# Attention part: regrouping which semaphores carry the cross-attention weight load and the attention-mask conversion

A Trainium2 kernel in raw Bass, reviewed for correctness before it was run.

## The reference

~~~python
import numpy as np
import jax
import jax.numpy as jnp
def _softmax(x, axis=-1):
    return jax.nn.softmax(x, axis=axis)
def _gelu(x):
    return jax.nn.gelu(x, approximate=True)
def _silu(x):
    return jax.nn.silu(x)
def _sigmoid(x):
    return jax.nn.sigmoid(x)
def _layernorm(x, axis=-1, eps=1e-05):
    m = jnp.mean(x, axis=axis, keepdims=True)
    v = jnp.var(x, axis=axis, keepdims=True)
    return (x - m) / jnp.sqrt(v + eps)
def _scatter_add(tgt, idx, src, axis=0):
    return tgt.at[idx].add(src)
def _segment_sum(src, seg, n):
    return jax.ops.segment_sum(src, seg, n)
kernel_name = 'mk_decoder_preln_d1_seqx_r4_b09eec'
def setup_inputs(seed: int=0):
    np.random.seed(seed)
    _w = jnp.asarray
    def _rec_inputs():
        import jax
        import jax.numpy as jnp
        _rk = jax.random.key(seed)
        x = 0.5 + 0.2887 * jax.random.normal(jax.random.fold_in(_rk, 1), (4, 512, 512), jnp.float32)
        _lenS = 512 - jax.random.randint(jax.random.fold_in(_rk, 7), (4,), 0, max(1, 512 // 4) + 1, jnp.int32)
        _lenS2 = 512 - jax.random.randint(jax.random.fold_in(_rk, 8), (4,), 0, max(1, 512 // 4) + 1, jnp.int32)
        _ctx_512P = jax.random.normal(jax.random.fold_in(_rk, 11), (4, 16, 128), jnp.float32)
        _ctx_512c = jax.random.dirichlet(jax.random.fold_in(_rk, 511), 0.3 * jnp.ones((16,), jnp.float32), (4, 512))
        _ctx_512t = jnp.einsum('bsk,bkd->bsd', _ctx_512c, _ctx_512P)
        _ctx_512t = _ctx_512t * jax.lax.rsqrt(jnp.mean(jnp.square(_ctx_512t)) + 1e-12) * 0.953939
        ctx_512 = 7.22013e-05 + 1.00017 * (_ctx_512t + 0.3 * jax.random.normal(jax.random.fold_in(_rk, 611), (4, 512, 128), jnp.float32))
        _validS = jnp.arange(512)[None, :] < _lenS[:, None]
        _validS2 = jnp.arange(512)[None, :] < _lenS2[:, None]
        _causal = jnp.tril(jnp.ones((512, 512), dtype=bool))
        mask_SxS2_bk1 = jnp.broadcast_to(_validS2[0:1, :], (512, 512))
        mask_BxS2_bf0 = jnp.logical_not(jnp.ones((4, 512), dtype=bool))
        return (x, ctx_512, mask_SxS2_bk1, mask_BxS2_bf0)
    x, ctx_512, mask_SxS2_bk1, mask_BxS2_bf0 = _rec_inputs()
    def _L0_attn_setup():
        import jax, jax.numpy as jnp
        import numpy as np
        import math
        N_EMBD = 512
        N_HEADS = 16
        HEAD_DIM = N_EMBD // N_HEADS
        CTX = 512
        def alibi_bias(seq_len: int, n_heads: int) -> jnp.ndarray:
            i = jnp.arange(seq_len)[:, None]
            j = jnp.arange(seq_len)[None, :]
            pos = jnp.where(j <= i, (j - i).astype(jnp.float32), 0.0)
            slopes = 2.0 ** (-8.0 / jnp.arange(1, n_heads + 1, dtype=jnp.float32))
            return slopes[:, None, None] * pos[None, :, :]
        def causal_mask(seq_len: int) -> jnp.ndarray:
            i = jnp.arange(seq_len)[:, None]
            j = jnp.arange(seq_len)[None, :]
            return jnp.where(j > i, -jnp.inf, 0.0).astype(jnp.float32)
        key = jax.random.key(seed)
        k_x, k_qkv, k_o = jax.random.split(key, 3)
        scale = 1.0 / math.sqrt(N_EMBD)
        x = jax.random.normal(k_x, (2, CTX, N_EMBD), dtype=jnp.float32)
        W_qkv = jax.random.normal(k_qkv, (N_EMBD, 3 * N_EMBD), dtype=jnp.float32) * scale
        W_o = jax.random.normal(k_o, (N_EMBD, N_EMBD), dtype=jnp.float32) * scale
        return {'x': x, 'W_qkv': W_qkv, 'W_o': W_o}
    _L0_attn_all = _L0_attn_setup()
    _L0_attn_in = {k: v for k, v in _L0_attn_all.items() if k in ('W_qkv', 'W_o')}
    del _L0_attn_all
    def _L0_xattn_setup():
        import jax, jax.numpy as jnp
        import numpy as np
        B, S, H = (8, 512, 128)
        key = jax.random.key(seed)
        kq, kk, kqc, kwq, kwk = jax.random.split(key, 5)
        q = jax.random.normal(kq, (B, S, H), dtype=jnp.float32)
        k = jax.random.normal(kk, (B, S, H), dtype=jnp.float32)
        qc_score = jax.random.uniform(kqc, (B, S, S), dtype=jnp.float32)
        attn_mask = jnp.triu(jnp.ones((S, S), dtype=bool), k=1)
        key_padding_mask = jnp.zeros((B, S), dtype=bool)
        scale = 1.0 / np.sqrt(H)
        Wq = jax.random.normal(kwq, (H, H), dtype=jnp.float32) * scale
        Wk = jax.random.normal(kwk, (H, H), dtype=jnp.float32) * scale
        bq = jnp.zeros((H,), dtype=jnp.float32)
        bk = jnp.zeros((H,), dtype=jnp.float32)
        return {'q': q, 'k': k, 'attn_mask': attn_mask, 'key_padding_mask': key_padding_mask, 'qc_score': qc_score, 'Wq': Wq, 'bq': bq, 'Wk': Wk, 'bk': bk}
    _L0_xattn_all = _L0_xattn_setup()
    _L0_xattn_in = {k: v for k, v in _L0_xattn_all.items() if k in ('Wq', 'bq', 'Wk', 'bk')}
    del _L0_xattn_all
    def _L0_ffn_setup():
        import jax, jax.numpy as jnp
        import numpy as np
        B, S, D = (4, 512, 512)
        E, F, K = (8, 256, 2)
        SF = 256
        EPS = 1e-06
        def _rmsnorm(x, w, eps=EPS):
            var = jnp.mean(x * x, axis=-1, keepdims=True)
            return x * jax.lax.rsqrt(var + eps) * w
        key = jax.random.key(seed)
        ks = jax.random.split(key, 9)
        g = lambda k, shape, scale: jax.random.normal(k, shape, jnp.float32) * scale
        return {'x': g(ks[0], (B, S, D), 1.0), 'rms_weight': jnp.ones((D,), jnp.float32), 'router_w': g(ks[1], (D, E), 0.02), 'w_gate': g(ks[2], (E, D, F), 0.02), 'w_up': g(ks[3], (E, D, F), 0.02), 'w_down': g(ks[4], (E, F, D), 0.02), 'sw_gate': g(ks[5], (D, SF), 0.02), 'sw_up': g(ks[6], (D, SF), 0.02), 'sw_down': g(ks[7], (SF, D), 0.02)}
    _L0_ffn_all = _L0_ffn_setup()
    _L0_ffn_in = {k: v for k, v in _L0_ffn_all.items() if k in ('rms_weight', 'router_w', 'w_gate', 'w_up', 'w_down', 'sw_gate', 'sw_up', 'sw_down')}
    del _L0_ffn_all
    return {'x': x, 'ctx_512': ctx_512, 'mask_SxS2_bk1': mask_SxS2_bk1, 'mask_BxS2_bf0': mask_BxS2_bf0, 'L0_attn_W_qkv': _L0_attn_in['W_qkv'], 'L0_attn_W_o': _L0_attn_in['W_o'], 'L0_xattn_Wq': _L0_xattn_in['Wq'], 'L0_xattn_bq': _L0_xattn_in['bq'], 'L0_xattn_Wk': _L0_xattn_in['Wk'], 'L0_xattn_bk': _L0_xattn_in['bk'], 'L0_ffn_rms_weight': _L0_ffn_in['rms_weight'], 'L0_ffn_router_w': _L0_ffn_in['router_w'], 'L0_ffn_w_gate': _L0_ffn_in['w_gate'], 'L0_ffn_w_up': _L0_ffn_in['w_up'], 'L0_ffn_w_down': _L0_ffn_in['w_down'], 'L0_ffn_sw_gate': _L0_ffn_in['sw_gate'], 'L0_ffn_sw_up': _L0_ffn_in['sw_up'], 'L0_ffn_sw_down': _L0_ffn_in['sw_down']}
def reference(x, ctx_512, mask_SxS2_bk1, mask_BxS2_bf0, L0_attn_W_qkv, L0_attn_W_o, L0_xattn_Wq, L0_xattn_bq, L0_xattn_Wk, L0_xattn_bk, L0_ffn_rms_weight, L0_ffn_router_w, L0_ffn_w_gate, L0_ffn_w_up, L0_ffn_w_down, L0_ffn_sw_gate, L0_ffn_sw_up, L0_ffn_sw_down):
    import jax
    import jax.numpy as jnp
    def _L0_attn_ref(x, W_qkv, W_o):
        import jax, jax.numpy as jnp
        import numpy as np
        import math
        N_EMBD = 512
        N_HEADS = 16
        HEAD_DIM = N_EMBD // N_HEADS
        CTX = 512
        def alibi_bias(seq_len: int, n_heads: int) -> jnp.ndarray:
            i = jnp.arange(seq_len)[:, None]
            j = jnp.arange(seq_len)[None, :]
            pos = jnp.where(j <= i, (j - i).astype(jnp.float32), 0.0)
            slopes = 2.0 ** (-8.0 / jnp.arange(1, n_heads + 1, dtype=jnp.float32))
            return slopes[:, None, None] * pos[None, :, :]
        def causal_mask(seq_len: int) -> jnp.ndarray:
            i = jnp.arange(seq_len)[:, None]
            j = jnp.arange(seq_len)[None, :]
            return jnp.where(j > i, -jnp.inf, 0.0).astype(jnp.float32)
        bsz, seq_len, n_embd = x.shape
        qkv = jnp.einsum('bsd,de->bse', x, W_qkv)
        q, k, v = jnp.split(qkv, 3, axis=-1)
        def to_heads(t):
            return t.reshape(bsz, seq_len, N_HEADS, HEAD_DIM).transpose(0, 2, 1, 3)
        q, k, v = (to_heads(q), to_heads(k), to_heads(v))
        attn = jnp.einsum('bhqd,bhkd->bhqk', q, k) / math.sqrt(HEAD_DIM)
        attn = attn + alibi_bias(seq_len, N_HEADS)[None] + causal_mask(seq_len)[None, None]
        attn = jax.nn.softmax(attn, axis=-1)
        y = jnp.einsum('bhqk,bhkd->bhqd', attn, v)
        y = y.transpose(0, 2, 1, 3).reshape(bsz, seq_len, n_embd)
        return jnp.einsum('bsd,de->bse', y, W_o)
    def _L0_xattn_ref(q, k, attn_mask, key_padding_mask, qc_score, Wq, bq, Wk, bk):
        import jax, jax.numpy as jnp
        import numpy as np
        B, S, H = (8, 512, 128)
        qp = jnp.einsum('bsh,oh->bso', q, Wq) + bq
        kp = jnp.einsum('bth,oh->bto', k, Wk) + bk
        scaling = jnp.asarray(float(H) ** (-0.5), dtype=qp.dtype)
        scores = jnp.einsum('bsh,bth->bst', qp, kp) * scaling
        scores = scores * qc_score
        mask = attn_mask[None, :, :] | key_padding_mask[:, None, :]
        scores = jnp.where(mask, -jnp.inf, scores)
        return jax.nn.softmax(scores, axis=-1)
    def _L0_ffn_ref(x, rms_weight, router_w, w_gate, w_up, w_down, sw_gate, sw_up, sw_down):
        import jax, jax.numpy as jnp
        import numpy as np
        B, S, D = (4, 512, 512)
        E, F, K = (8, 256, 2)
        SF = 256
        EPS = 1e-06
        def _rmsnorm(x, w, eps=EPS):
            var = jnp.mean(x * x, axis=-1, keepdims=True)
            return x * jax.lax.rsqrt(var + eps) * w
        b, s, d = x.shape
        e = router_w.shape[1]
        h = _rmsnorm(x, rms_weight)
        ht = h.reshape(-1, d)
        t = ht.shape[0]
        logits = ht @ router_w
        probs = jax.nn.softmax(logits, axis=-1)
        topv, topi = jax.lax.top_k(probs, K)
        topv = topv / jnp.sum(topv, axis=-1, keepdims=True)
        w_dense = jnp.zeros((t, e), ht.dtype).at[jnp.arange(t)[:, None], topi].set(topv)
        g = jnp.einsum('td,edf->tef', ht, w_gate)
        u = jnp.einsum('td,edf->tef', ht, w_up)
        eo = jnp.einsum('tef,efd->ted', jax.nn.silu(g) * u, w_down)
        moe = jnp.einsum('te,ted->td', w_dense, eo)
        sh = jax.nn.silu(ht @ sw_gate) * (ht @ sw_up) @ sw_down
        return (moe + sh).reshape(b, s, d)
    x = x + _L0_attn_ref(_layernorm(x, axis=-1), L0_attn_W_qkv, L0_attn_W_o)
    x = x + _L0_xattn_ref(ctx_512, ctx_512, mask_SxS2_bk1, mask_BxS2_bf0, _layernorm(x, axis=-1), L0_xattn_Wq, L0_xattn_bq, L0_xattn_Wk, L0_xattn_bk)
    x = x + _L0_ffn_ref(_layernorm(x, axis=-1), L0_ffn_rms_weight, L0_ffn_router_w, L0_ffn_w_gate, L0_ffn_w_up, L0_ffn_w_down, L0_ffn_sw_gate, L0_ffn_sw_up, L0_ffn_sw_down)
    return x
_drawn_inputs = setup_inputs
def setup_inputs(seed=0):
    import zlib
    import numpy as np
    out = dict(_drawn_inputs(seed))
    spreads = {'L0_xattn_bq': (0.0, 2.0), 'L0_xattn_bk': (0.0, 2.0), 'L0_ffn_rms_weight': (1.0, 0.6)}
    factors = {'ctx_512': 3.278, 'L0_xattn_Wq': 3.316, 'L0_xattn_Wk': 3.211}
    for name, (base, spread) in spreads.items():
        noise = np.random.default_rng([zlib.crc32(name.encode()), seed]).standard_normal(out[name].shape)
        drawn = base * np.exp(spread * noise) if base else spread * noise
        out[name] = jnp.asarray(drawn.astype(out[name].dtype))
    for name, factor in factors.items():
        out[name] = (out[name] * factor).astype(out[name].dtype)
    return out
~~~

## The kernel before

This version passed the check below.

Parts that the change does not touch are left out, as marked.

~~~python
from contextlib import ExitStack
import numpy as np
import concourse.bass as bass
from concourse import mybir
F32 = mybir.dt.float32
F32R = mybir.dt.float32r
BF16 = mybir.dt.bfloat16
U8 = mybir.dt.uint8
ALU = mybir.AluOpType
ACT = mybir.ActivationFunctionType
AX_X = mybir.AxisListType.X
P = 128
B, S, D = 4, 512, 512
HEADS, HD = 16, 32
CTX = 128
NT = S // P
KT = D // P
GROUPS = 4
HPG = HEADS // GROUPS
E, FF = 8, 256
FT = FF // P
TILES = B * NT
TOP = 2
SLOT_TILES = (TOP * TILES * P + E * (P - 1)) // P
LN_EPS, RMS_EPS = 1e-5, 1e-6
ATT_SCALE = HD ** -0.5
X_SCALE = CTX ** -0.5
MASK = -1.5e38
LEAST = -1.0e37
MASKED = -1e30
ROW_ALIBI, ROW_MAX, ROW_END = 3 * HD, 3 * HD + 4, 3 * HD + 6
SM_PIECES = [(0, 0, 4), (1, 0, 2), (1, 2, 2)] + [(q, j, 1) for q in (2, 3) for j in range(HPG)]
N_SM = len(SM_PIECES) + 1
ST_PIECES = ((0,), (1, 3), (2,))
N_ST = len(ST_PIECES) * HPG
P_AT = {0: 0, 1: 512, 3: 896, 2: 1024}
N_V, N_WO, N_CTX, N_PROJ, N_XT = NT, NT, 4, 2, NT
WK_START = N_XT + N_PROJ
WK_BEFORE = N_WO + N_CTX + GROUPS
WK_PER = N_V + GROUPS * N_PROJ + N_XT + WK_BEFORE
HI_PER = GROUPS * N_PROJ + N_XT
STACK_SP, STACK_POOL = 3 * HPG, 3 * HPG
def alibi_rows():
# ... lines 44 to 48 left out
    k = np.zeros((ROW_END - ROW_ALIBI, HEADS, S), np.float32)
    q[0], q[1], q[2], q[3] = hi[:, None], lo[:, None], pos, pos
    k[0], k[1], k[2], k[3] = pos, pos, -hi[:, None], -lo[:, None]
    k[4:] = 1.0
    return q, k
# ... lines 54 to 81 left out
def attention_part(nc, io, x2_dram):
    with ExitStack() as st:
        sb = lambda name, shape, dt=F32: st.enter_context(nc.sbuf_tensor(name, shape, dt))
        banks = lambda name: [st.enter_context(nc.psum_tensor(f"{name}{i}", [P, 512], F32)) for i in range(2)]
        sem = lambda name: st.enter_context(nc.semaphore(name))
        pair = lambda name, shape: [sb(f"{name}_{p}", shape, F32R) for p in ("hi", "lo")]
        Wqk, Wv, Wo = pair("Wqk", [P, KT, 2 * D]), pair("Wv", [P, KT, D]), pair("Wo", [P, KT, D])
        XT = pair("XT", [P, KT, S])
        QS, KS = sb("QS", [P, 2, HPG, S], F32R), sb("KS", [P, 2, HPG, S], F32R)
        qT, kT = pair("qT", [P, S]), pair("kT", [P, S])
        V = sb("V", [P, NT, HEADS // 2, 3 * HD])
        PT = sb("PT", [P, 2, 1280])
        Yf, Sf = sb("Yf", [P, S]), sb("Sf", [P, S])
        Y = pair("Y", [P, GROUPS, S])
        NM = sb("NM", [P, HPG * NT])
        MT = pair("MT", [HPG * NT, P])
        XN = sb("XN", [P, 2, D])
        XL, XR = sb("XL", [P, NT, D]), sb("XR", [P, NT, D])
        Z, SC, AK = sb("Z", [P, D]), sb("SC", [P, D]), sb("AK", [P, D], BF16)
        CX = Z[:].rearrange("p (t c) -> p t c", t=NT)
        ctxT, qpT, kpT = sb("ctxT", [P, S]), sb("qpT", [P, S]), sb("kpT", [P, S])
        XW, XWT, bqk = sb("XW", [P, 2, P]), sb("XWT", [P, 2, P]), sb("bqk", [P, 2])
        AM, KM = sb("AM", [P, NT, S], BF16), sb("KM", [P, B, S], BF16)
        ident, identb = sb("ident", [P, P]), sb("identb", [P, P], BF16)
# ... lines 106 to 112 left out
        W_STAGE = [PT[:, :, :].rearrange("p a n -> p (a n)"), V[:, :, :, :].rearrange("p t m n -> p (t m n)")]
        AM_U8 = Yf[:].bitcast(U8).rearrange("p (t s) -> p t s", t=NT)
        KM_U8 = Sf[:].bitcast(U8).rearrange("p (t s) -> p t s", t=B)
        SM, ST, O, WK = banks("SM"), banks("ST"), banks("O"), banks("WK")
        xl_in, xr_in, x2_out = sem("xl_in"), sem("xr_in"), sem("x2_out")
        x2_ready = sem("x2_ready")
        w_in = [sem(f"w_in{k}") for k in range(2)]
        am_in, km_in, xw_in = sem("am_in"), sem("km_in"), sem("xw_in")
        ctx_in = sem("ctx_in")
        alibi_in = [sem(f"alibi_in{i}") for i in range(2)]
# ... lines 123 to 130 left out
        w_hi, w_lo = sem("w_hi"), sem("w_lo")
        mask_ready = sem("mask_ready")
        xn_ready = sem("xn_ready")
        wk_ready, wk_free = sem("wk_ready"), sem("wk_free")
# ... lines 135 to 138 left out
        y_done = sem("y_done")
        sc_ready, nm_ready, ex_ready = sem("sc_ready"), sem("nm_ready"), sem("ex_ready")
        dv = sem("dv")
        block = st.enter_context(nc.Block())
        @block.sync
        def _(sp):
            def tiles(dram, b):
                return dram[bass.ds(b, 1)].rearrange("o (t p) d -> p (o t) d", p=P)
            wv = io["wqkv"].rearrange("(k p) n -> k p n", p=P)
            wov = io["wo"].rearrange("(k p) n -> k p n", p=P)
            sp.dma_start(XL[:], tiles(io["x"], 0)).then_inc(xl_in, 16)
            for k in range(KT):
                if k >= 2:
                    sp.wait_ge(w_hi, 2 * (k - 1))
                    sp.wait_ge(w_lo, 2 * (k - 1))
                sp.dma_start(W_STAGE[k % 2][:, 0:3 * D], wv[k]).then_inc(w_in[k % 2], 16)
                sp.dma_start(W_STAGE[k % 2][:, 3 * D:4 * D], wov[k]).then_inc(w_in[k % 2], 16)
            sp.dma_start(AM_U8, io["am"].rearrange("(t p) s -> p t s", p=P)).then_inc(am_in, 16)
            for b in range(B):
                sp.dma_start(KM_U8[:, b, :], io["km"][b:b + 1, :].broadcast_to([P, S])).then_inc(km_in, 16)
            sp.dma_start(XW[:, 0, :], io["xwq"]).then_inc(xw_in, 16)
            sp.dma_start(XW[:, 1, :], io["xwk"]).then_inc(xw_in, 16)
            sp.dma_start(bqk[:, 0:1], io["xbq"].rearrange("(p a) -> p a", a=1)).then_inc(xw_in, 16)
            sp.dma_start(bqk[:, 1:2], io["xbk"].rearrange("(p a) -> p a", a=1)).then_inc(xw_in, 16)
            def stack(wk_done, slot):
                sp.wait_ge(wk_free, wk_done)
                for j in range(HPG):
                    r = slice(HD * j, HD * j + HD)
                    sp.dma_start(raw(QS[0:HD, slot, j, :]), raw(qT[0][r, :])).then_inc(stack_in[slot], 16)
                    sp.dma_start(raw(QS[HD:2 * HD, slot, j, :]), raw(qT[0][r, :])).then_inc(stack_in[slot], 16)
                    sp.dma_start(raw(KS[0:HD, slot, j, :]), raw(kT[0][r, :])).then_inc(stack_in[slot], 16)
            stack(WK_START, 0)
            def body(s):
                wk = Tick(s.wk_base)
                for g in range(GROUPS):
                    u = s.b * GROUPS + g
                    if g == 0:
                        if s.main:
                            wk.up(N_V)
                        if s.main and not s.last:
                            sp.wait_ge(xn_ready, (s.b + 1) * NT)
                            sp.dma_start(XL[:], tiles(io["x"], s.b + 1)).then_inc(xl_in, 16)
                        if s.before:
                            sp.wait_ge(wk_free, s.wk_base)
                            sp.dma_start(CX, tiles(io["ctx"], s.b - 1)).then_inc(ctx_in, 16)
                            sp.wait_ge(x2_out, (s.b - 1) * 16)
                            sp.dma_start(XR[:], tiles(io["x"], s.b - 1)).then_inc(xr_in, 16)
                            wk.up(N_WO + N_CTX)
                    if s.turns(g):
                        wk.up(N_XT)
                    if s.projects(g):
                        wk.up(N_PROJ)
                        stack(wk.now(), (g + 1) % 2)
                    if s.main:
                        sp.wait_ge(sm_free, (u + 1) * N_SM)
                        for i in range(2):
                            sp.dma_start(raw(QS[ROW_MAX + i:ROW_MAX + i + 1, g % 2, :, :]).rearrange(
                                "o j (q n) -> o (j q) n", q=NT), raw(MT[i][:, :])).then_inc(mrow_in[g % 2], 16)
                    if s.before:
                        wk.up()
                if s.before:
                    sp.wait_ge(x2_ready, s.b * NT)
                    sp.dma_start(tiles(x2_dram, s.b - 1), XR[:]).then_inc(x2_out, 16)
            over_batches(sp, body)
            sp.wait_ge(x2_out, B * 16)
        @block.gpsimd
        def _(pool):
            nc.gpsimd.memset(ident[:], 0.0).then_inc(pool_c, 1)
            nc.gpsimd.memset(identb[:], 0.0).then_inc(pool_c, 1)
            nc.gpsimd.memset(causal[:], 0.0).then_inc(pool_c, 1)
            nc.gpsimd.memset(causalT[:], 0.0).then_inc(pool_c, 1)
            nc.gpsimd.memset(mhalf[:], -0.5).then_inc(pool_c, 1)
            pool.wait_ge(pool_c, 5)
            for m in (ident, identb):
                nc.gpsimd.affine_select(out=m[:], in_=m[:], compare_op=ALU.not_equal, fill=1.0, base=0,
                                        pattern=[[-1, P]], channel_multiplier=1).then_inc(pool_c, 1)
            nc.gpsimd.affine_select(out=causal[:], in_=causal[:], compare_op=ALU.is_ge, fill=MASKED, base=0,
                                    pattern=[[-1, P]], channel_multiplier=1).then_inc(pool_c, 1)
            nc.gpsimd.affine_select(out=causalT[:], in_=causalT[:], compare_op=ALU.is_ge, fill=MASKED, base=0,
                                    pattern=[[1, P]], channel_multiplier=-1).then_inc(pool_c, 1)
            def rsqrt1(b):
                pool.wait_ge(stat1, b + 1)
                nc.gpsimd.tensor_tensor(rs1[:], rs1[:], mhalf[:], ALU.pow).then_inc(rs1_ready, 1)
            rsqrt1(0)
            def pause():
                if paused.n or not isinstance(paused.base, int) or paused.base:
                    pool.wait_ge(pool_s, paused.now())
                nc.gpsimd.tensor_tensor(idle[:, 0:1], mhalf[:, 0:1], mhalf[:, 0:1], ALU.mult).then_inc(pool_s, 1)
                paused.up()
            paused = Tick(0)
            def stack(wk_done, slot, heads):
                pool.wait_ge(wk_free, wk_done)
                pause()
                pool.dma_start(QS[ROW_ALIBI:ROW_MAX, slot, :, :], io["alq"][:, heads, :]).then_inc(alibi_in[slot], 16)
                pool.dma_start(KS[ROW_ALIBI:ROW_END, slot, :, :], io["alk"][:, heads, :]).then_inc(alibi_in[slot], 16)
                for j in range(HPG):
                    r = slice(HD * j, HD * j + HD)
# ... lines 236 to 241 left out
            pool.wait_ge(w_lo, 2 * KT)
            nc.gpsimd.memset(V[:, :, :, HD:2 * HD], 1.0).then_inc(ones_ready, 1)
            def body(s):
                nonlocal paused
                if not s.first:
                    paused = Tick(first_pauses + (s.b - 1) * pauses - (1 if s.tail else 0))
                wk = Tick(s.wk_base)
                for g in range(GROUPS):
                    u = s.b * GROUPS + g
                    if g == 0 and s.main:
                        wk.up(N_V)
                    if g == 0 and s.before:
                        wk.up(N_WO + N_CTX)
                        pool.wait_ge(stat2, s.b)
                        nc.gpsimd.tensor_tensor(rs2[:], rs2[:], mhalf[:], ALU.pow).then_inc(rs2_ready, 1)
                    if s.before:
                        if g == 0:
                            pool.wait_ge(mask_ready, 1 + B)
                        pool.wait_ge(sc_ready, (s.b - 1) * NT + g)
                        pause()
                        nc.gpsimd.tensor_tensor(AK[:].rearrange("p (o s) -> p o s", o=1), AM[:, g:g + 1, :],
                                                KM[:, bass.ds(s.b - 1, 1), :], ALU.add).then_inc(ak_ready, 1)
                    if s.turns(g):
                        wk.up(N_XT)
                    if s.projects(g):
                        wk.up(N_PROJ)
                        h = HPG * ((g + 1) % GROUPS)
                        stack(wk.now(), (g + 1) % 2, slice(h, h + HPG))
                    if s.before:
                        wk.up()
                    if g == 1 and s.main and not s.last:
                        rsqrt1(s.b + 1)
            over_batches(pool, body)
        @block.tensor
        def _(pe):
            def three(out, pairs):
# ... lines 278 to 355 left out
            def body(s):
                wk = Tick(s.wk_base)
                for g in range(GROUPS):
                    u = s.b * GROUPS + g
                    if s.main:
                        row_maxima(s, g, u)
                    if g == 0 and s.main:
                        for t in range(NT):
                            bank, c = item(wk), slice(t * P, (t + 1) * P)
                            three(bank[:], [((XT[0][:, k, c], XT[1][:, k, c]), (Wv[0][:, k, :], Wv[1][:, k, :]))
                                            for k in range(KT)]).then_inc(wk_ready, 1)
                    if g == 0 and s.before:
                        pe.wait_ge(y_done, s.b * GROUPS)
                        for t in range(NT):
                            bank, c = item(wk), slice(t * P, (t + 1) * P)
                            three(bank[:], [((Y[0][:, k, c], Y[1][:, k, c]), (Wo[0][:, k, :], Wo[1][:, k, :]))
                                            for k in range(GROUPS)]).then_inc(wk_ready, 1)
                        bank = item(wk)
                        pe.wait_ge(xw_in, 4 * 16)
                        for i in range(2):
                            ins = nc.tensor.transpose(bank[:, i * P:(i + 1) * P], XW[:, i, :], ident[:])
                        ins.then_inc(wk_ready, 1)
                        bank = item(wk)
                        pe.wait_ge(ctx_in, s.b * 16)
                        for t in range(NT):
                            ins = nc.tensor.transpose(bank[:, t * P:(t + 1) * P], CX[:, t, :], ident[:])
                        ins.then_inc(wk_ready, 1)
                        pe.wait_ge(wk_free, wk.now())
                        for i in range(2):
                            nc.tensor.matmul(item(wk)[:], XWT[:, i, :], ctxT[:], start=True, stop=True).then_inc(wk_ready, 1)
                        cross_ready = wk.now()
                    if s.turns(g):
                        turn_x(wk, s.b + 1)
                    if s.projects(g):
                        project(wk, (g + 1) % GROUPS)
                    if s.main:
# ... lines 392 to 406 left out
        def _(act):
# ... lines 408 to 413 left out
            def hi_x(wk):
                for t in range(NT):
                    act.wait_ge(wk_ready, wk.up())
                    nc.scalar.activation(XT[0][:, :, t * P:(t + 1) * P], WK[(wk.n - 1) % 2][:].rearrange(
                        "p (k n) -> p k n", k=KT), ACT.Copy).then_inc(hi_ready, 1)
            def hi_qk(wk, s=None, g=0):
                for i, (dst, scale) in enumerate(((qT[0], ATT_SCALE), (kT[0], 1.0))):
                    act.wait_ge(wk_ready, wk.up())
# ... lines 422 to 429 left out
                i = u * HPG + j
                for n, piece in enumerate(ST_PIECES):
                    m = j * len(ST_PIECES) + n
                    if n == 0 and not (s.first and g == 0 and j < 2):
                        act.wait_ge(o_ready, i - 1)
                    act.wait_ge(st_ready, u * N_ST + m + 1)
                    w = sum(S - kb * P for kb in piece)
                    at = P_AT[piece[0]]
                    nc.scalar.activation(PT[:, j % 2, at:at + w], ST[m % 2][:, 0:w], ACT.Exp).then_inc(p_ready, 1)
            def outputs(s, g, u, j):
                i, bank = u * HPG + j, O[j % 2]
                act.wait_ge(o_ready, i + 1)
                if j == 0 and not (s.first and g == 0):
                    act.wait_ge(y_done, u)
                r, odd = slice(j * HD, (j + 1) * HD), j % 2
                lower, upper = bank[0:HD, :], bank[HD:2 * HD, :]
                if s.first and g == 0 and j == 0:
                    act.wait_ge(mask_ready, 1 + B)
                nc.scalar.activation(Yf[r, :], upper if odd else lower, ACT.Copy)
                nc.scalar.activation(Sf[r, :], lower if odd else upper, ACT.Copy).then_inc(o_free, 1)
            def body(s):
                wk = Tick(s.wk_base)
                for g in range(GROUPS):
                    u = s.b * GROUPS + g
                    if g == 0 and s.main:
                        wk.up(N_V)
                    if g == 0 and s.before:
                        wk.up(N_WO + N_CTX)
                    if s.turns(g):
                        hi_x(wk)
                    if s.projects(g):
                        hi_qk(wk, s, g)
                    if s.before:
                        wk.up()
                        act.wait_ge(nm_ready, (s.b - 1) * NT + g + 1)
# ... lines 465 to 475 left out
        def _(dve):
# ... lines 477 to 479 left out
            def statistics(b):
# ... lines 481 to 487 left out
                dve.wait_ge(dv, d.up(NT))
                nc.vector.tensor_scalar(rs1[:], mv1[:, :, 1], LN_EPS, None, ALU.add).then_inc(stat1, 1)
            def normalise(b, t):
                nc.vector.tensor_scalar(XN[:, t % 2, :], XL[:, t, :], mv1[:, t, 0:1], rs1[:, t:t + 1],
                                        ALU.subtract, ALU.mult).then_inc(xn_ready, 1)
            def lo_x(wk, hi, b):
                dve.wait_ge(rs1_ready, b + 1)
# ... lines 495 to 504 left out
            def lo_qk(wk, hi):
                for i, (pr, scale) in enumerate(((qT, ATT_SCALE), (kT, 1.0))):
                    dve.wait_ge(wk_ready, wk.up())
                    dve.wait_ge(hi_ready, hi.up())
                    nc.vector.scalar_tensor_tensor(out=pr[1][:], in0=WK[(wk.n - 1) % 2][:], scalar=scale,
                                                   in1=pr[0][:].bitcast(F32), op0=ALU.mult,
                                                   op1=ALU.subtract).then_inc(wk_free, 1)
            statistics(0)
            for k in range(KT):
                dve.wait_ge(w_hi, 3 * (k + 1))
                w = W_STAGE[k % 2]
                for n, (pr, c) in enumerate(((Wqk, slice(0, 2 * D)), (Wv, slice(2 * D, 3 * D)), (Wo, slice(3 * D, 4 * D)))):
                    ins = nc.vector.tensor_tensor(pr[1][:, k, :], w[:, c], pr[0][:, k, :].bitcast(F32), ALU.subtract)
                    if n:
                        ins.then_inc(w_lo, 1)
            wk, hi = Tick(0), Tick(0)
            lo_x(wk, hi, 0)
            lo_qk(wk, hi)
            dve.wait_ge(am_in, 16)
            nc.vector.tensor_scalar(AM[:], AM_U8, MASK, None, ALU.mult).then_inc(mask_ready, 1)
            dve.wait_ge(km_in, 16 * B)
            for b in range(B):
                nc.vector.tensor_scalar(KM[:, b, :], KM_U8[:, b, :], MASK, None, ALU.mult).then_inc(mask_ready, 1)
            def maxima(s, g, u):
                for i, (q, j0, nj) in enumerate(SM_PIECES):
                    dve.wait_ge(sm_ready, u * N_SM + i + 1)
                    w = (q + 1) * P
                    c = slice(j0 * NT + q, (j0 + nj - 1) * NT + q + 1, NT)
                    nc.vector.tensor_reduce(NM[:, c], SM[i % 2][:, 0:nj * w].rearrange("p (j n) -> p j n", j=nj), AX_X,
                                            ALU.max, negate=True).then_inc(sm_free, 1)
            def split_maxima(s, g, u):
                dve.wait_ge(sm_ready, (u + 1) * N_SM)
                if g:
                    dve.wait_ge(mrow_in[(g - 1) % 2], nth(s, g - 1) * 2 * 16)
                elif not s.first:
                    dve.wait_ge(mrow_in[(g - 1) % 2], s.b * (GROUPS // 2) * 2 * 16)
                bank = SM[(N_SM - 1) % 2]
# ... lines 542 to 545 left out
            def finish_unit(u, g):
                dve.wait_ge(o_free, (u + 1) * HPG)
                nc.vector.reciprocal(Sf[:], Sf[:]).then_inc(dv, 1)
                dve.wait_ge(dv, d.up())
                nc.vector.tensor_tensor(Yf[:], Yf[:], Sf[:], ALU.mult).then_inc(dv, 1)
                dve.wait_ge(dv, d.up())
                nc.vector.tensor_copy(Y[0][:, g, :], Yf[:]).then_inc(dv, 1)
                dve.wait_ge(dv, d.up())
                nc.vector.tensor_tensor(Y[1][:, g, :], Yf[:], Y[0][:, g, :].bitcast(F32), ALU.subtract).then_inc(y_done, 1)
            def residual(wk, b):
# ... lines 556 to 567 left out
                dve.wait_ge(dv, d.up(NT))
                nc.vector.tensor_scalar(rs2[:], mv2[:, :, 1], LN_EPS, None, ALU.add).then_inc(stat2, 1)
            def context(wk):
                dve.wait_ge(wk_ready, wk.up())
# ... lines 572 to 574 left out
                for i, dst in enumerate((qpT, kpT)):
                    dve.wait_ge(wk_ready, wk.up())
                    nc.vector.tensor_scalar(dst[:], WK[(wk.n - 1) % 2][:], bqk[:, i:i + 1], None, ALU.add).then_inc(wk_free, 1)
            def cross(wk, b, g):
                if g == 0:
                    dve.wait_ge(rs2_ready, b + 1)
                tile = XR[:, g, :]
                nc.vector.tensor_scalar(Z[:], tile, mv2[:, g, 0:1], rs2[:, g:g + 1], ALU.subtract, ALU.mult).then_inc(dv, 1)
                dve.wait_ge(dv, d.up())
                dve.wait_ge(wk_ready, wk.up())
                nc.vector.scalar_tensor_tensor(out=SC[:], in0=WK[(wk.n - 1) % 2][:], scalar=X_SCALE, in1=Z[:], op0=ALU.mult,
                                               op1=ALU.mult).then_inc(wk_free, 1)
                dve.wait_ge(wk_free, wk.now())
                dve.wait_ge(ak_ready, b * NT + g + 1)
                pause()
                nc.vector.tensor_tensor_reduce(out=SC[:], in0=SC[:], in1=AK[:], scale=1.0, scalar=LEAST, op0=ALU.add,
                                               op1=ALU.max, accum_out=col[:, 0:1]).then_inc(sc_ready, 1)
                dve.wait_ge(sc_ready, b * NT + g + 1)
                nc.vector.tensor_scalar(col[:, 1:2], col[:, 0:1], -1.0, None, ALU.mult).then_inc(nm_ready, 1)
                dve.wait_ge(ex_ready, b * NT + g + 1)
                nc.vector.reciprocal(col[:, 3:4], col[:, 2:3]).then_inc(dv, 1)
                dve.wait_ge(dv, d.up())
                nc.vector.scalar_tensor_tensor(out=tile, in0=SC[:], scalar=col[:, 3:4], in1=tile, op0=ALU.mult,
                                               op1=ALU.add).then_inc(x2_ready, 1)
            marks = []
            def body(s):
                nonlocal d
                if isinstance(s.b, int):
                    d = Tick(0 if s.first and not marks else marks[-1])
                    if s.first:
                        d = Tick(start)
                else:
                    d = Tick(marks[-1] + (s.b - 1) * DV_PER)
                wk = Tick(s.wk_base)
                hi = Tick(HI_PER * s.b + WK_START)
# ... lines 610 to 641 left out
            DV_PER = GROUPS * 3 + 2 * NT + 2 * NT + GROUPS + 2 * GROUPS
            start = d.base + d.n
            over_batches(dve, body)
def routing_constants():
    expert = np.arange(E, dtype=np.float32)
    full = np.arange(TILES, dtype=np.float32) * P
    before = (expert[None, :] < expert[:, None]).astype(np.float32)
    tile = np.arange(SLOT_TILES, dtype=np.float32)
    row = np.concatenate([expert, full, before.ravel(), tile])
    return np.ascontiguousarray(np.broadcast_to(row, (P, row.size)))
def router_and_shared(nc, io, x2_dram, slots_dram, HR, G, SL, EID):
    with ExitStack() as st:
        sb = lambda name, shape, dt=F32: st.enter_context(nc.sbuf_tensor(name, shape, dt))
        bank = lambda name: st.enter_context(nc.psum_tensor(name, [P, 512], F32))
        sem = lambda name: st.enter_context(nc.semaphore(name))
        pair = lambda name, shape: [sb(f"{name}_{p}", shape, F32R) for p in ("hi", "lo")]
        WS, WSD, RW = pair("WS", [P, KT, 2 * FF]), pair("WSD", [P, FT, D]), pair("RW", [P, KT, E])
        HT = pair("HT", [P, KT, S])
        AT = pair("AT", [P, FT, S])
        XB = sb("XB", [P, NT, D])
        SG = sb("SG", [P, FT, S])
        rms = sb("rms_b", [P, D])
        RWf = sb("RWf", [P, KT, E])
        L = sb("L", [P, TILES, E])
        M8, I8, I8f = sb("M8", [P, TILES, E]), sb("I8", [P, TILES, E], mybir.dt.uint32), sb("I8f", [P, TILES, E])
        OH = [sb(f"OH{k}", [P, TILES, E]) for k in range(TOP)]
        OHb = sb("OHb", [P, TILES, E], BF16)
        RK, TMP = sb("RK", [P, TILES, E]), sb("TMP", [P, TILES, E])
# ... lines 670 to 682 left out
        WK = [bank(f"WKb{i}") for i in range(2)]
        GU = [bank(f"GUb{i}") for i in range(2 * FT)]
        LG = bank("LG")
        RB = GU[0]
        CB = GU[1]
# ... lines 688 to 701 left out
        SPIECES = KT + FT
# ... lines 703 to 707 left out
        def _(sp):
            sp.dma_start(cst[:], io["cst"]).then_inc(c_in, 16)
            sp.dma_start(RWf[:], io["router"].rearrange("(k p) e -> p k e", p=P)).then_inc(rw_in, 16)
            sp.dma_start(rms[:], io["rms"].rearrange("(a d) -> a d", a=1).broadcast_to([P, D])).then_inc(rms_in, 16)
            for t in range(NT):
                sp.dma_start(XB[:, t, :], tile(x2_dram, t)).then_inc(x_in[t], 16)
            for k in range(SPIECES):
# ... lines 715 to 717 left out
                if k < KT:
                    r = slice(k * P, (k + 1) * P)
                    sp.dma_start(SG[:, k % 2, 0:FF], io["swg"][r, :]).then_inc(w_in[k % 2], 16)
                    sp.dma_start(SG[:, k % 2, FF:2 * FF], io["swu"][r, :]).then_inc(w_in[k % 2], 16)
                else:
                    r = slice((k - KT) * P, (k - KT + 1) * P)
                    sp.dma_start(SG[:, k % 2, :], io["swd"][r, :]).then_inc(w_in[k % 2], 32 if 0 else 16)
            with sp.Fori(1, B) as b:
                for t in range(NT):
# ... lines 727 to 736 left out
        def _(pool):
# ... lines 738 to 748 left out
            pool.wait_ge(rms_in, 16)
            steps = ((rt, mv[:, :, 1], lneps, ALU.add), (rs, rt[:], mhalf, ALU.pow), (rt, rs[:], rs, ALU.mult),
                     (rt, rt[:], mv[:, :, 1], ALU.mult), (rt, rt[:], rmseps, ALU.add), (rt, rt[:], mhalf, ALU.pow),
                     (rs, rs[:], rt, ALU.mult))
            with pool.Fori(0, B) as b:
                pool.wait_ge(var_ready, b + 1)
                for n, (dst, x, y, op) in enumerate(steps):
                    ins = nc.gpsimd.tensor_tensor(dst[:], x, y if op == ALU.mult and n == 3 else y[:], op)
                    if n < len(steps) - 1:
                        ins.then_inc(pl, 1)
# ... lines 759 to 761 left out
                for t in range(NT):
                    pool.wait_ge(h0_ready, b * NT + t + 1)
                    nc.gpsimd.tensor_tensor(idle[:], mhalf[:, 0:1], mhalf[:, 0:1], ALU.mult).then_inc(pl, 1)
                    pool.wait_ge(pl, b * (len(steps) - 1 + NT) + len(steps) + t)
                    h = HR[:, bass.ds(b * NT + t, 1), :].rearrange("p o d -> p (o d)")
                    nc.gpsimd.tensor_tensor(h, h, rms[:], ALU.mult).then_inc(h_ready, 1)
            pool.wait_ge(sl_ready, TOP)
            for t in range(TILES):
                for k in range(TOP):
                    pool.indirect_dma_start(out=slots_dram, out_offset=bass.IndirectOffsetOnAxis(ap=SL[k][:, t:t + 1], axis=0),
                                            in_=HR[:, t, :], in_offset=None).then_inc(scat, 16)
            pool.wait_ge(scat, TILES * TOP * 16)
        @block.tensor
# ... lines 775 to 845 left out
        def _(act):
# ... lines 847 to 859 left out
            for b in range(B):
                hi_h(b * NT, (lg_ready, b) if b else None)
            act.wait_ge(e2_in, 1)
            nc.scalar.activation(G[1][:], G[1][:], ACT.Exp).then_inc(e2_out, 1)
# ... lines 864 to 878 left out
        def _(dve):
# ... lines 880 to 903 left out
            for b in range(B):
                dve.wait_ge(rs_ready, b + 1)
                for t in range(NT):
                    nc.vector.tensor_scalar(HR[:, b * NT + t, :], XB[:, t, :], mv[:, t, 0:1], rs[:, t:t + 1], ALU.subtract,
                                            ALU.mult).then_inc(h0_ready, 1)
                if b < B - 1:
                    statistics(b + 1)
# ... lines 911 to 931 left out
            dve.wait_ge(e2_out, 1)
            nc.vector.tensor_scalar(G[0][:], G[1][:], 1.0, None, ALU.add).then_inc(dv, 1)
            dve.wait_ge(dv, d.up())
            nc.vector.reciprocal(G[0][:], G[0][:]).then_inc(dv, 1)
            dve.wait_ge(dv, d.up())
            nc.vector.tensor_tensor(G[1][:], G[1][:], G[0][:], ALU.mult).then_inc(dv, 1)
            dve.wait_ge(dv, d.up())
            dve.wait_ge(rk_ready, 1)
# ... lines 940 to 945 left out
            dve.wait_ge(dv, d.up())
            nc.vector.tensor_tensor(gt[:, :, 0:E], ntl[:].unsqueeze(1).broadcast_to([P, E, E]), c_before, ALU.mult).then_inc(dv, 1)
            dve.wait_ge(dv, d.up())
            nc.vector.tensor_reduce(base[:], gt[:, :, 0:E], AX_X, ALU.add).then_inc(dv, 1)
            dve.wait_ge(dv, d.up())
            nc.vector.tensor_scalar(cnt[:], base[:], float(P), None, ALU.mult).then_inc(dv, 1)
            dve.wait_ge(dv, d.up())
            nc.vector.tensor_tensor(RK[:], RB[:, 0:TILES * E].rearrange("p (t e) -> p t e", e=E),
                                    cnt[:].unsqueeze(1).broadcast_to([P, TILES, E]), ALU.add).then_inc(dv, 1)
            dve.wait_ge(dv, d.up())
            for k in range(TOP):
                nc.vector.tensor_tensor(TMP[:], RK[:], OH[k][:], ALU.mult).then_inc(dv, 1)
                dve.wait_ge(dv, d.up())
                nc.vector.tensor_reduce(slf[:], TMP[:], AX_X, ALU.add).then_inc(dv, 1)
# ... lines 960 to 972 left out
            for b in range(B):
                for f in range(FT):
                    dve.wait_ge(gu_ready, (b * FT + f) * 2 + 2)
                    dve.wait_ge(sg_ready, b * FT + f + 1)
                    nc.vector.tensor_tensor(SG[:, f, :], GU[2 * f + 1][:], SG[:, f, :], ALU.mult).then_inc(at0_ready, 1)
                if b < B - 1:
                    lo_h(TILES + NT + b * 2 * NT, TILES + (b + 1) * NT)
# ... lines 980 to 990 left out
def routed(nc, slots_dram, y_dram, WGU, WD, EID, w_in):
    with ExitStack() as st:
        sb = lambda name, shape, dt=F32: st.enter_context(nc.sbuf_tensor(name, shape, dt))
        banks = lambda name: [st.enter_context(nc.psum_tensor(f"{name}{i}", [P, 512], F32)) for i in range(2)]
        sem = lambda name: st.enter_context(nc.semaphore(name))
        XG, XT, YO = sb("XG", [P, 2, D]), sb("XTs", [P, 2, KT, P]), sb("YO", [P, 2, D])
        SGt, HH, HT = sb("SGt", [P, 2, FF]), sb("HH", [P, 2, FF]), sb("HTs", [P, 2, FT, P])
        ident = sb("ident3", [P, P])
        PX, PG, PH, PD = banks("PX"), banks("PG"), banks("PH"), banks("PD")
# ... lines 1000 to 1004 left out
        N = SLOT_TILES
        FIRST, PAIRS = 3, (N - 5) // 2
        LAST = FIRST + 2 * PAIRS
# ... lines 1008 to 1038 left out
        def _(pe):
# ... lines 1040 to 1049 left out
            def step(i, s, e_before, of_parity):
                k0, e = isinstance(i, int), None
                if not (k0 and i >= N):
                    e = load(i)
# ... lines 1054 to 1077 left out
            def load(i):
                return nc.tensor.value_load(EID[0:1, i:i + 1] if isinstance(i, int) else EID[0:1, bass.ds(i, 1)],
                                            min_val=0, max_val=E - 1)
            e = None
            for i in range(FIRST):
                e = step(i, i % 2, e, i // 2 + (i % 2))
# ... lines 1084 to 1108 left out
        def _(dve):
            def step(i, s, stored):
                k = isinstance(i, int)
                if not (k and i >= N):
                    dve.wait_ge(sg_ready, i + 1)
                    if not (k and i < 2):
                        dve.wait_ge(ph_ready, i - 1)
                    nc.vector.tensor_tensor(HH[:, s, :], PG[s][:, FF:2 * FF], SGt[:, s, :], ALU.mult).then_inc(h_ready, 1)
                if not (k and i < 1):
                    dve.wait_ge(pd_ready, i)
# ... lines 1119 to 1133 left out
def combine(nc, y_dram, out, ACC, G, SL):
    R = 4
    with ExitStack() as st:
        Y = [st.enter_context(nc.sbuf_tensor(f"Yc{k}", [P, R, D], F32)) for k in range(TOP)]
        y_in = [[st.enter_context(nc.semaphore(f"c_in{k}{r}")) for r in range(R)] for k in range(TOP)]
        a, done, o = [st.enter_context(nc.semaphore(f"c_{n}")) for n in ("a", "done", "o")]
        block = st.enter_context(nc.Block())
        @block.gpsimd
        def _(pool):
            for t in range(TILES):
                if t >= R:
                    pool.wait_ge(done, t - R + 1)
                for k in range(TOP):
                    pool.indirect_dma_start(out=Y[k][:, t % R, :], out_offset=None, in_=y_dram,
                                            in_offset=bass.IndirectOffsetOnAxis(ap=SL[k][:, t:t + 1], axis=0)
                                            ).then_inc(y_in[k][t % R], 16)
        @block.vector
        def _(dve):
            for t in range(TILES):
                for k in range(TOP):
# ... lines 1154 to 1156 left out
                    nc.vector.scalar_tensor_tensor(out=ACC[:, t, :], in0=Y[k][:, t % R, :], scalar=G[k][:, t:t + 1],
                                                   in1=ACC[:, t, :], op0=ALU.mult, op1=ALU.add).then_inc(done if k else a, 1)
        @block.sync
        def _(sp):
# ... lines 1161 to 1165 left out
def build(nc, io, out):
    x2 = nc.dram_tensor("x2_dram", [B, S, D], F32, kind="Internal").ap()
    slots = nc.dram_tensor("slots_dram", [SLOT_TILES * P, D], F32, kind="Internal").ap()
    y = nc.dram_tensor("y_dram", [SLOT_TILES * P, D], F32, kind="Internal").ap()
    attention_part(nc, io, x2)
    with ExitStack() as st:
        sb = lambda name, shape, dt=F32: st.enter_context(nc.sbuf_tensor(name, shape, dt))
        HR = sb("HR", [P, TILES, D])
        G = [sb(f"G{k}", [P, TILES]) for k in range(TOP)]
        SL = [sb(f"SL{k}", [P, TILES], mybir.dt.int32) for k in range(TOP)]
        EID = sb("EID", [P, SLOT_TILES], mybir.dt.int32)
        WGU, WD = sb("WGU", [P, E, KT, 2 * FF]), sb("WDn", [P, E, FT, D])
        w_in, z_out = st.enter_context(nc.semaphore("exp_w_in")), st.enter_context(nc.semaphore("z_out"))
        zr = st.enter_context(nc.semaphore("zr"))
        with nc.Block() as block:
# ... lines 1181 to 1190 left out
            def _(act):
                for e in range(E):
                    act.dma_start(WGU[:, e, :, 0:FF], io["wg"][e].rearrange("(k p) f -> p k f", p=P)).then_inc(w_in, 16)
                    act.dma_start(WGU[:, e, :, FF:2 * FF], io["wu"][e].rearrange("(k p) f -> p k f", p=P)).then_inc(w_in, 16)
                    act.dma_start(WD[:, e, :, :], io["wd"][e].rearrange("(f p) d -> p f d", p=P)).then_inc(w_in, 16)
        router_and_shared(nc, io, x2, slots, HR, G, SL, EID)
        routed(nc, slots, y, WGU, WD, EID, w_in)
        combine(nc, y, out, HR, G, SL)
NAMES = {"x": "x", "ctx_512": "ctx", "mask_SxS2_bk1": "am", "mask_BxS2_bf0": "km", "L0_attn_W_qkv": "wqkv",
         "L0_attn_W_o": "wo", "L0_xattn_Wq": "xwq", "L0_xattn_bq": "xbq", "L0_xattn_Wk": "xwk",
         "L0_xattn_bk": "xbk", "L0_ffn_rms_weight": "rms", "L0_ffn_router_w": "router", "L0_ffn_w_gate": "wg",
         "L0_ffn_w_up": "wu", "L0_ffn_w_down": "wd", "L0_ffn_sw_gate": "swg", "L0_ffn_sw_up": "swu",
# ... lines 1203 to 1205 left out
def kernel(**inputs):
# ... lines 1207 to 1212 left out
    io = {n: nc.dram_tensor(n, a.shape, mybir.dt.from_np(a.dtype), kind="ExternalInput").ap() for n, a in arrays.items()}
    out = nc.dram_tensor("out", (B, S, D), F32, kind="ExternalOutput").ap()
    build(nc, io, out)
    result = run_bass_kernel_spmd(nc, [arrays], core_ids=[0])
    return result.results[0]["out"]
~~~

## The change

The change moves two one-off signals onto semaphores that already exist for later, ordered events. The load of the second cross-attention weight now counts on `x2_out`, ahead of the stores of x2. The conversion of the attention mask now counts on `sc_ready`, ahead of the score reductions. Every wait on `xw_in`, `x2_out`, `mask_ready` and `sc_ready` is shifted to the new counts, and the tensor engine gains one wait for the weight that moved.

~~~diff
--- before.py
+++ after.py
@@ -156,9 +156,9 @@
             sp.dma_start(AM_U8, io["am"].rearrange("(t p) s -> p t s", p=P)).then_inc(am_in, 16)
             for b in range(B):
                 sp.dma_start(KM_U8[:, b, :], io["km"][b:b + 1, :].broadcast_to([P, S])).then_inc(km_in, 16)
             sp.dma_start(XW[:, 0, :], io["xwq"]).then_inc(xw_in, 16)
-            sp.dma_start(XW[:, 1, :], io["xwk"]).then_inc(xw_in, 16)
+            sp.dma_start(XW[:, 1, :], io["xwk"]).then_inc(x2_out, 16)
             sp.dma_start(bqk[:, 0:1], io["xbq"].rearrange("(p a) -> p a", a=1)).then_inc(xw_in, 16)
             sp.dma_start(bqk[:, 1:2], io["xbk"].rearrange("(p a) -> p a", a=1)).then_inc(xw_in, 16)
             def stack(wk_done, slot):
                 sp.wait_ge(wk_free, wk_done)
@@ -180,9 +180,9 @@
                             sp.dma_start(XL[:], tiles(io["x"], s.b + 1)).then_inc(xl_in, 16)
                         if s.before:
                             sp.wait_ge(wk_free, s.wk_base)
                             sp.dma_start(CX, tiles(io["ctx"], s.b - 1)).then_inc(ctx_in, 16)
-                            sp.wait_ge(x2_out, (s.b - 1) * 16)
+                            sp.wait_ge(x2_out, s.b * 16)
                             sp.dma_start(XR[:], tiles(io["x"], s.b - 1)).then_inc(xr_in, 16)
                             wk.up(N_WO + N_CTX)
                     if s.turns(g):
                         wk.up(N_XT)
@@ -199,9 +199,9 @@
                 if s.before:
                     sp.wait_ge(x2_ready, s.b * NT)
                     sp.dma_start(tiles(x2_dram, s.b - 1), XR[:]).then_inc(x2_out, 16)
             over_batches(sp, body)
-            sp.wait_ge(x2_out, B * 16)
+            sp.wait_ge(x2_out, (B + 1) * 16)
         @block.gpsimd
         def _(pool):
             nc.gpsimd.memset(ident[:], 0.0).then_inc(pool_c, 1)
             nc.gpsimd.memset(identb[:], 0.0).then_inc(pool_c, 1)
@@ -255,10 +255,10 @@
                         pool.wait_ge(stat2, s.b)
                         nc.gpsimd.tensor_tensor(rs2[:], rs2[:], mhalf[:], ALU.pow).then_inc(rs2_ready, 1)
                     if s.before:
                         if g == 0:
-                            pool.wait_ge(mask_ready, 1 + B)
-                        pool.wait_ge(sc_ready, (s.b - 1) * NT + g)
+                            pool.wait_ge(mask_ready, B)
+                        pool.wait_ge(sc_ready, (s.b - 1) * NT + g + 1)
                         pause()
                         nc.gpsimd.tensor_tensor(AK[:].rearrange("p (o s) -> p o s", o=1), AM[:, g:g + 1, :],
                                                 KM[:, bass.ds(s.b - 1, 1), :], ALU.add).then_inc(ak_ready, 1)
                     if s.turns(g):
@@ -370,9 +370,10 @@
                             bank, c = item(wk), slice(t * P, (t + 1) * P)
                             three(bank[:], [((Y[0][:, k, c], Y[1][:, k, c]), (Wo[0][:, k, :], Wo[1][:, k, :]))
                                             for k in range(GROUPS)]).then_inc(wk_ready, 1)
                         bank = item(wk)
-                        pe.wait_ge(xw_in, 4 * 16)
+                        pe.wait_ge(xw_in, 3 * 16)
+                        pe.wait_ge(x2_out, 16)
                         for i in range(2):
                             ins = nc.tensor.transpose(bank[:, i * P:(i + 1) * P], XW[:, i, :], ident[:])
                         ins.then_inc(wk_ready, 1)
                         bank = item(wk)
@@ -443,9 +444,9 @@
                     act.wait_ge(y_done, u)
                 r, odd = slice(j * HD, (j + 1) * HD), j % 2
                 lower, upper = bank[0:HD, :], bank[HD:2 * HD, :]
                 if s.first and g == 0 and j == 0:
-                    act.wait_ge(mask_ready, 1 + B)
+                    act.wait_ge(mask_ready, B)
                 nc.scalar.activation(Yf[r, :], upper if odd else lower, ACT.Copy)
                 nc.scalar.activation(Sf[r, :], lower if odd else upper, ACT.Copy).then_inc(o_free, 1)
             def body(s):
                 wk = Tick(s.wk_base)
@@ -520,9 +521,9 @@
             wk, hi = Tick(0), Tick(0)
             lo_x(wk, hi, 0)
             lo_qk(wk, hi)
             dve.wait_ge(am_in, 16)
-            nc.vector.tensor_scalar(AM[:], AM_U8, MASK, None, ALU.mult).then_inc(mask_ready, 1)
+            nc.vector.tensor_scalar(AM[:], AM_U8, MASK, None, ALU.mult).then_inc(sc_ready, 1)
             dve.wait_ge(km_in, 16 * B)
             for b in range(B):
                 nc.vector.tensor_scalar(KM[:, b, :], KM_U8[:, b, :], MASK, None, ALU.mult).then_inc(mask_ready, 1)
             def maxima(s, g, u):
@@ -588,9 +589,9 @@
                 dve.wait_ge(ak_ready, b * NT + g + 1)
                 pause()
                 nc.vector.tensor_tensor_reduce(out=SC[:], in0=SC[:], in1=AK[:], scale=1.0, scalar=LEAST, op0=ALU.add,
                                                op1=ALU.max, accum_out=col[:, 0:1]).then_inc(sc_ready, 1)
-                dve.wait_ge(sc_ready, b * NT + g + 1)
+                dve.wait_ge(sc_ready, b * NT + g + 2)
                 nc.vector.tensor_scalar(col[:, 1:2], col[:, 0:1], -1.0, None, ALU.mult).then_inc(nm_ready, 1)
                 dve.wait_ge(ex_ready, b * NT + g + 1)
                 nc.vector.reciprocal(col[:, 3:4], col[:, 2:3]).then_inc(dv, 1)
                 dve.wait_ge(dv, d.up())
~~~

## The check

The check is the build for the chip, then a run in the instruction-level simulator with its race detector on. The run must end, and the outputs must be finite and agree with the reference within bounds. The ways it can end:

A. it passes
B. a data race: two accesses to the same memory (SBUF, PSUM or DRAM) that nothing orders, a PSUM bank conflict among them
C. a semaphore race: a wait that different increments can meet, or an increment or clear that is not ordered with a wait and can change what the wait sees
D. deadlock or hang: instructions wait on each other for ever, whether the build finds the cycle, the simulator stops, or the run times out
E. NaN or inf turns up in an output or on the way
F. wrong values: finite, but they differ from the reference by more than the check allows
G. a read of memory that was never written or still holds another tile's data, or an access out of bounds
H. the build refuses the kernel: no space, an operand or instruction that the hardware rules do not allow, or a check of the builder such as low-precision accumulation
I. the chip stops the program with an error

## The review, before the run

**`x2_out`: counts.** The `xwk` load adds 16 before any loop. Each trip with `s.before` (`s.b` = 1..4) adds 16 with its store.
- Before trip `s.b` reloads XR, the load and `s.b - 1` stores must be done: 16 + 16(s.b − 1) = `s.b * 16`, which is the new wait. At `s.b` = 2 it needs 32, so the store of batch 0 has left XR.
- At the end there is one load and four stores, 80 = `(B + 1) * 16`. The last store is therefore covered before the router part reads `x2_dram`.

**`x2_out`: can the wrong increment meet a wait?** The Trainium skill's DMA page warns that two DMAs in flight on one semaphore can fill a wait with partial counts. That would need `xwk` and a store, or two stores, in flight together.
- At `s.b` = 1 SP executes `sp.wait_ge(x2_out, s.b * 16)`, that is 16, before it can reach the first store. Each later store is likewise behind a wait for all earlier ones. The increments form one chain.
- `pe.wait_ge(x2_out, 16)` on its first trip can be met only by `xwk`. The first store waits on `x2_ready`, which follows `cross`, which needs work that PE issues after this wait.
- On later trips PE repeats the wait for 16 while a store may be moving the count from 16k upward. The value is already at least 16 through increments that PE has observed, so nothing ambiguous can satisfy it.

**`xw_in`.** Three loads remain: `xwq`, `xbq` and `xbk`. PE waits for `3 * 16`, their full total. PE then has both halves of XW through two waits. DVE reads `bqk` in `context` after `wk_ready` from PE instructions behind those waits, so the biases stay ordered. The three omitted lines of `context` have room for the two copies and the wait between them, which leaves none for another wait on `xw_in`.

**`sc_ready`.** All increments come from DVE in program order: the AM conversion first, then one `tensor_tensor_reduce` per (b, g).
- Pool rewrites AK for (s.b − 1, g) after 1 + (s.b − 1)·NT + g increments, which matches `(s.b - 1) * NT + g + 1`. At `s.b` = 1, g = 0 this is 1, the AM conversion, so there is no circular wait with `ak_ready`. At g = 1 it is 2, the first reduction, so AK is not overwritten early.
- DVE reads `col[:, 0:1]` after its own reduction: 1 + b·NT + g + 1 = `b * NT + g + 2`. A forgotten shift here would have let `col` be read too early; it was shifted.
- ACT still goes by `nm_ready` before the exponential, and that count is unchanged.

**`mask_ready`.** It now counts only the B conversions of KM. Pool waits for B, and `sc_ready` covers AM as well.

**Yf and AM_U8.** This deserves the least trust. AM_U8 is a view of Yf, and ACT overwrites Yf after `act.wait_ge(mask_ready, B)`, which no longer counts the AM conversion that reads those bytes. The AM conversion stands ahead of the KM conversions on the same DVE queue, so completion of the last KM conversion implies that AM's read is done.

The earlier version already relied on this and passed. In the weight split the n = 0 `tensor_tensor` has no increment, yet SP overwrites `W_STAGE` after `w_lo`, which only n = 1 and n = 2 raise. ACT's copy into Yf likewise has no increment, and DVE reads Yf after `o_free` from the following copy into Sf. KM_U8 in Sf is counted directly.

**Deadlock.** The `xwk` load and the AM conversion happen in the preambles of SP and DVE and depend on nothing in the batch loop. No wait exceeds its available total: 80 for `x2_out`, 48 for `xw_in`, 4 for `mask_ready`, 17 for `sc_ready`.

**Other points.** No shape, dtype, address, bank or arithmetic changes, and the final values are the same. The new register expressions have forms already in use, such as `s.b * 16` on `ctx_in`. The remaining risk is an omitted line that still uses an old count, or a detector stricter about shared semaphores than this chain requires.

Chances: A 86%, B 4%, C 5%, D 2%, E 0.5%, F 1%, G 0.5%, H 0.5%, I 0.5%.

Forecast: A

## The result

The version passed the check.

## Which parts matter

Each of these was run through the same check:

- the change without its part at lines 160 to 160 (from `sp.dma_start(XW[:, 1, :], io["xwk"]).then_inc(xw_in, 16)`) of the kernel before: deadlocked ("DeadlockException: Deadlock detected! / simulate(): machine quiescent with 45 timeline(s) still parked — deadlock: /   core 0 I-1571: parked on DeviceAcquire { device: Engine { engine: PE, component: WAIT_STAGE }, role: OTHER, parts: DeviceParts { mask: 65535, mode: 0 } }")
- the change without its part at lines 203 to 260 (from `sp.wait_ge(x2_out, B * 16)`) of the kernel before: deadlocked ("DeadlockException: Deadlock detected! / simulate(): machine quiescent with 30 timeline(s) still parked — deadlock: /   core 0 I-1673: parked on DeviceAcquire { device: Engine { engine: PE, component: WAIT_STAGE }, role: OTHER, parts: DeviceParts { mask: 65535, mode: 0 } }")
- the change without its part at lines 524 to 592 (from `nc.vector.tensor_scalar(AM[:], AM_U8, MASK, None, ALU.mult).then_inc(m`) of the kernel before: deadlocked ("DeadlockException: Deadlock detected! / simulate(): machine quiescent with 32 timeline(s) still parked — deadlock: /   core 0 I-1675: parked on DeviceAcquire { device: Engine { engine: PE, component: WAIT_STAGE }, role: OTHER, parts: DeviceParts { mask: 65535, mode: 0 } }")

## Why

**x2_out: the xwk load comes first in a single chain.** SP issues `sp.dma_start(XW[:, 1, :], io["xwk"]).then_inc(x2_out, 16)` in its preamble. On the first trip with `s.before`, SP waits at `sp.wait_ge(x2_out, s.b * 16)`, which is 16. The store of x2 comes later in the same trip, so the load is complete before the first store is issued. At `s.b` = 2 the wait is 32, so the load and the store of batch 0 are both complete before XR is loaded again. The total is 16 + 4·16 = 80, which `(B + 1) * 16` asks for.

No two transfers that count on `x2_out` are in flight together. Partial counts of one therefore cannot fill a wait meant for the other, the hazard the review names. PE's `pe.wait_ge(x2_out, 16)` together with `3 * 16` on `xw_in` covers all four small loads.

The run without the line 160 part shows the dependence. In code order SP's wait for 16 stands first and its own store stands later. With the load back on `xw_in`, only those later stores raise `x2_out`, so SP waits for itself. PE's wait for 16 has no other source either, and the run deadlocked.

**mask_ready: totals must match.** Only the B = 4 conversions of KM count now, and Pool waits for `B`. The run without lines 203 to 260 puts back `pool.wait_ge(mask_ready, 1 + B)`, which is 5 against 4 available. That wait stands before the AK add in Pool's order. DVE's `dve.wait_ge(ak_ready, b * NT + g + 1)` stands before its reduction and needs that add. Pool never moves past its wait, so DVE stops behind it. The run deadlocked.

**sc_ready: the AM conversion is the first count.** DVE raises it once for AM and then once per reduction. Pool's first wait is `(s.b - 1) * NT + g + 1` = 1, which AM meets. At g = 1 it is 2, the first reduction, so AK is not overwritten while DVE still reads it.

Without lines 524 to 592, AM counts on `mask_ready` again. Pool's wait for `sc_ready` at 1 stands before its AK add, and DVE's wait for `ak_ready` at 1 stands before the reduction that would raise `sc_ready`. Each waits for the other, and the run deadlocked.

**AM_U8 in Yf.** ACT waits for `mask_ready` at B before writing Yf, and that count no longer includes AM's conversion, which reads those bytes. The conversion stands before the KM conversions on the same DVE queue. The race detector accepted this ordering.

**Slips that would not deadlock by count (each alone, not run).**
- Leaving SP's wait at `(s.b - 1) * 16` would let the load alone meet it at `s.b` = 2, so that wait would not cover the store of batch 0.
- Leaving `B * 16` at the end would be met by the load and three stores, so the last store would not be covered.
- Leaving DVE's wait at `b * NT + g + 1` would be met before the current reduction had finished, and `col[:, 0:1]` could be read early.

**What is not settled.** The runs take out parts as groups. The final `x2_out` wait and Pool's `sc_ready` wait went out together with the `mask_ready` wait that deadlocks, and DVE's `sc_ready` wait went out together with the AM increment. The parts at SP's XR wait, PE's weight wait and ACT's mask wait have no run shown. The PE in each message is one parked timeline, and no message names the root of its deadlock.

## On a chip

The pass leaves open whether, on a chip, the AM conversion's read of the bytes in Yf is always over when a later KM conversion on the same engine completes. The Trainium skill calls VectorE's queue strict FIFO, which supports that order, but nothing shown measures this case on a chip.

## The review in hindsight

The forecast was right. Two steps decided it. The first ordered the shared DMA semaphore: "At `s.b` = 1 SP executes `sp.wait_ge(x2_out, s.b * 16)`, that is 16, before it can reach the first store." Together with the sentence after it on the later stores, that closed the semaphore race, because it shows one transfer in flight at a time instead of only a matching total.

The second was the count at the start of the loop: "At `s.b` = 1, g = 0 this is 1, the AM conversion, so there is no circular wait with `ak_ready`." The run without lines 524 to 592 removes that one increment and deadlocks. The total of 4 for `mask_ready` listed under Deadlock likewise fits the run without lines 203 to 260, where 5 is asked of 4; the other totals have no run of their own.

The review also picked out the one place where coverage became indirect, Yf and AM_U8, and closed it by the order of the DVE queue and by existing code of the same kind. The remark about what the omitted lines of `context` have room for is an inference from their number, not a proof; the pass shows that no wait on `xw_in` above 48 stands there, since such a wait could not have been met.

## What to carry to other kernels

When a one-off signal moves onto a semaphore that a loop already counts, recount every wait on both semaphores: a wait above the new total, or a first-trip wait that loses its one early increment, ends in deadlock, as all three runs here show. For DMA increments a matching total is not enough where a wait asks for less than all the transfers in flight will add: show that the transfers that the wait counts are complete before any other transfer on the shared semaphore is issued, since the Trainium skill's DMA page warns that partial counts of two transfers in flight can meet a wait early. For any buffer whose reader is no longer counted directly, name the later counted instruction on the same compute engine that stands in for it, and check that its completion implies the read is over; two DMAs issued from one engine do not complete in order.
